# A change to a kernel

A Trainium2 kernel in Tile for eight cores. Each change is traced through the code before it is run; then its result is given, and at the end why.

## The kernel

This version passes the check below.

~~~python
import concourse.bass as bass
import concourse.tile as tile
from concourse import mybir
F32 = mybir.dt.float32
BF = mybir.dt.bfloat16
HF = mybir.dt.float16
I32 = mybir.dt.int32
ACTF = mybir.ActivationFunctionType
ALU = mybir.AluOpType
AX = mybir.AxisListType
NB = 4
S = 128
D = 128
T = NB * S
H = 16
def input_shard_spec():
    c = ("core_a", "core_b", "hbm")
    return {
        "x": (c, None, None),
        "ctx_1024": (c, None, None),
        "mask_BxS2_fk1": (c, None),
    }
def bc(ap, axis, n):
    a = ap.unsqueeze(axis)
    shape = list(a.shape)
    shape[axis] = n
    return a.to_broadcast(shape)
def kernel(tc, ins, outs):
    nc = tc.nc
    out = outs[0]
    DV, AC, PO, PE = nc.vector, nc.scalar, nc.gpsimd, nc.tensor
    with tc.sbuf_pool(name="const", bufs=1) as cp, tc.sbuf_pool(name="work", bufs=2) as wk, \
            tc.psum_pool(name="pa", bufs=5) as pap, tc.psum_pool(name="pm", bufs=1) as pmp, \
            tc.psum_pool(name="py", bufs=1) as pyp:
        def pa():
            return pap.tile([128, 512], F32, name="a", tag="a")
        def pm(hf=0, dtype=F32):
            return pmp.tile([128, 512 if dtype == F32 else 1024], dtype, name="m%d" % hf, tag="m%d" % hf)
        def py():
            return pyp.tile([128, 512], F32, name="y", tag="y")
        ctx_sb = cp.tile([128, NB, D], BF, name="ctx_sb")
        x_sb = cp.tile([128, NB, D], BF, name="x_sb")
        w0n = cp.tile([128, 4, D], BF, name="w0n")
        gate0n = cp.tile([32, D], BF, name="gate0n")
        bqk = cp.tile([128, 3], BF, name="bqk")
        mask = cp.tile([128, NB], BF, name="mask")
        maskq = cp.tile([128, 2, 2], BF, name="maskq")
        bo_row = cp.tile([1, D], BF, name="bo_row")
        ebias = cp.tile([128, 32], BF, name="ebias")
        wq1 = cp.tile([128, 1024], BF, name="wq1")
        wk1 = cp.tile([128, 1024], BF, name="wk1")
        wv1 = cp.tile([128, 1024], BF, name="wv1")
        wo1 = cp.tile([128, 8, D], BF, name="wo1")
        f_w1 = cp.tile([128, 3072], BF, name="f_w1")
        f_w3 = cp.tile([128, 3072], BF, name="f_w3")
        f_w2 = cp.tile([128, 8, 3, D], BF, name="f_w2")
        g1 = cp.tile([128, 8], BF, name="g1")
        m_w1 = cp.tile([128, 640], BF, name="m_w1")
        m_w3 = cp.tile([128, 640], BF, name="m_w3")
        m_w2 = cp.tile([128, 5, D], BF, name="m_w2")
        SY, SC, GP = nc.sync, nc.scalar, nc.gpsimd
        ident = cp.tile([128, 128], BF, name="ident")
        identh = cp.tile([128, 128], HF, name="identh")
        ones = cp.tile([128, 128], BF, name="ones")
        nhalf = cp.tile([128, 2], F32, name="nhalf")
        DV.memset(ones[:], 1.0)
        SY.dma_start(out=ctx_sb[:], in_=ins["ctx_1024"][:, :, :].rearrange("b s d -> s b d"))
        SC.dma_start(out=x_sb[:].rearrange("p (h i) d -> p h (i d)", h=2),
                     in_=ins["x"][:, :, :].flatten_outer_dims().rearrange("(h p i) d -> p h (i d)", h=2, i=2))
        PO.affine_select(out=ident[:], in_=ones[:], pattern=[[-1, 128]], compare_op=ALU.is_equal,
                         fill=0.0, base=0, channel_multiplier=1)
        SY.dma_start(out=w0n[:, 1, :], in_=ins["L0_xattn_Wk"][:, :])
        SC.dma_start(out=w0n[:, 0, :], in_=ins["L0_xattn_Wq"][:, :])
        SY.dma_start(out=bqk[:, 1:2], in_=ins["L0_xattn_bk"][:].unsqueeze(1))
        SC.dma_start(out=bqk[:, 0:1], in_=ins["L0_xattn_bq"][:].unsqueeze(1))
        SY.dma_start(out=w0n[:, 2, :], in_=ins["L0_xattn_Wv"][:, :])
        SC.dma_start(out=w0n[:, 3, :], in_=ins["L0_xattn_Wo"][:, :])
        GP.dma_start(out=bqk[:, 2:3], in_=ins["L0_xattn_bv"][:].unsqueeze(1))
        GP.dma_start(out=bo_row[:], in_=ins["L0_xattn_bo"][:].unsqueeze(0))
        GP.dma_start(out=mask[:], in_=ins["mask_BxS2_fk1"][:, :].rearrange("b s -> s b"))
        GP.dma_start(out=maskq[:], in_=ins["mask_BxS2_fk1"][:, :].flatten().rearrange("(h p i) -> p h i", h=2, i=2))
        GP.dma_start(out=ebias[:], in_=ins["L0_ffn_e_bias"][:].partition_broadcast(128))
        SY.dma_start(out=gate0n[:], in_=ins["L0_ffn_gate_w"][:, :])
        SY.dma_start(out=wk1[:], in_=ins["L1_xattn_Wk"][:, :])
        SY.dma_start(out=wv1[:], in_=ins["L1_xattn_Wv"][:, :])
        DV.memset(nhalf[:], -0.5)
        DV.tensor_copy(identh[:], ident[:])
        jmask = cp.tile([128, 4], F32, name="jmask")
        DV.tensor_reduce(out=jmask[:], in_=ident[:].rearrange("p (i j e) -> p j i e", i=4, j=4, e=8),
                         axis=AX.XY, op=ALU.add)
        half = 16 * 96
        for c in range(2):
            for w, k in ((f_w1, "w1"), (f_w3, "w3")):
                SY.dma_start(out=w[:, c * half:(c + 1) * half].rearrange("h (e i) -> h e i", e=16),
                             in_=ins["L0_ffn_" + k][16 * c:16 * (c + 1), :, :].rearrange("e h i -> h e i"))
            SY.dma_start(out=f_w2[:, 4 * c:4 * c + 4, :, :],
                         in_=ins["L0_ffn_w2"][16 * c:16 * (c + 1), :, :].flatten_outer_dims().rearrange("(eh p ih) h -> p eh ih h", eh=4, ih=3))
        SY.dma_start(out=wq1[:], in_=ins["L1_xattn_Wq"][:, :])
        SY.dma_start(out=wo1[:], in_=ins["L1_xattn_Wo"][:, :].rearrange("(c p) d -> p c d", p=128))
        SY.dma_start(out=g1[:], in_=ins["L1_ffn_gate_w"][:, :])
        SY.dma_start(out=m_w1[:, 0:512].rearrange("p (e i) -> p e i", e=8), in_=ins["L1_ffn_w1"][:, :, :].rearrange("e d h -> d e h"))
        SY.dma_start(out=m_w3[:, 0:512].rearrange("p (e i) -> p e i", e=8), in_=ins["L1_ffn_w3"][:, :, :].rearrange("e d h -> d e h"))
        SY.dma_start(out=m_w2[:, 0:4, :], in_=ins["L1_ffn_w2"][:, :, :].flatten_outer_dims().rearrange("(c p) d -> p c d", p=128))
        SY.dma_start(out=m_w1[:, 512:640], in_=ins["L1_ffn_ws1"][:, :])
        SY.dma_start(out=m_w3[:, 512:640], in_=ins["L1_ffn_ws3"][:, :])
        SY.dma_start(out=m_w2[:, 4, :], in_=ins["L1_ffn_ws2"][:, :])
        def transpose(out_, in_, p=128):
            PE.transpose(out_, in_, (ident if in_.dtype == BF else identh)[0:p, 0:p])
        xb = cp.tile([128, NB, D], F32, name="xb")
        x1 = cp.tile([128, NB, D], F32, name="x1")
        x2 = cp.tile([128, NB, D], F32, name="x2")
        x3 = cp.tile([128, NB, D], F32, name="x3")
        xo = cp.tile([128, NB, D], BF, name="xo")
        recs = cp.tile([128, 2, NB, H], F32, name="recs")
        k1T = cp.tile([128, 8, T], HF, name="k1T")
        v1 = cp.tile([128, NB, 1024], HF, name="v1")
        maskf = cp.tile([128, NB], F32, name="maskf")
        maskqf = cp.tile([128, 2, 2], F32, name="maskqf")
        def two(t, hf):
            return t[:, 2 * hf:2 * hf + 2, :].rearrange("p a b -> p (a b)")
        def layernorm_T(src, hf, perm=False, masked=False, evac=None):
            st = wk.tile([128, 2, 6], F32, name="st", bufs=3)
            mv = wk.tile([128, 2, 2], F32, name="mv", bufs=3)
            rstd = wk.tile([128, 2], F32, name="rstd", bufs=3)
            xh = wk.tile([128, 2, D], HF, name="xh", bufs=3)
            for i in range(2):
                DV.bn_stats(st[:, i, :], src[:, 2 * hf + i, :])
            for i in range(2):
                DV.bn_aggr(mv[:, i, :], st[:, i, :])
            DV.tensor_scalar(rstd[:], mv[:, :, 1], 1e-5, None, op0=ALU.add)
            PO.tensor_tensor(rstd[:], rstd[:], nhalf[:], op=ALU.pow)
            if masked:
                DV.tensor_tensor(rstd[:], rstd[:], maskqf[:, hf, :], op=ALU.mult)
            for i in range(2):
                DV.tensor_scalar(xh[:, i, :], src[:, 2 * hf + i, :], mv[:, i, 0:1], rstd[:, i:i + 1],
                                 op0=ALU.subtract, op1=ALU.mult)
            tp = pm(hf, HF)
            for i in range(2):
                transpose(tp[:, i * 128:(i + 1) * 128], xh[:, i, :])
            xT = wk.tile([128, 256], HF, name="xT", bufs=6)
            if perm:
                DV.tensor_copy(xT[:].rearrange("d (b i p) -> d i b p", b=2, i=2), tp[:, 0:256].rearrange("d (i b p) -> d i b p", b=2, i=2))
            else:
                DV.tensor_copy(xT[:], tp[:, 0:256])
            return xT
        w0T = cp.tile([128, 4, D], BF, name="w0T")
        gate0T = cp.tile([128, 32], BF, name="gate0T")
        ctxT = cp.tile([128, T], BF, name="ctxT")
        kb = cp.tile([128, T], HF, name="kb")
        km = cp.tile([128, 4, T], HF, name="km")
        v0 = cp.tile([128, NB, H, 9], HF, name="v0")
        bqkf = cp.tile([128, 2], F32, name="bqkf")
        bvr = cp.tile([128, 128], BF, name="bvr")
        bias_t = cp.tile([128, 128], F32, name="bias_t")
        sel0 = cp.tile([32, 8, 128], HF, name="sel0")
        sel1 = cp.tile([8, 4, 128], HF, name="sel1")
        ctxm = cp.tile([128, NB, D], BF, name="ctxm")
        ctxmT = cp.tile([128, T], BF, name="ctxmT")
        def pa16(dtype):
            return pap.tile([128, 1024], dtype, name="a", tag="a")
        def prelude():
            t = pa16(BF)
            for b in range(NB):
                transpose(t[:, b * 128:(b + 1) * 128], ctx_sb[:, b, :])
            AC.copy(ctxT[:], t[:, 0:512])
            xa = layernorm_T(x_sb, 0, perm=True)
            t = pa16(BF)
            for i in (1, 0, 2, 3):
                transpose(t[:, i * 128:(i + 1) * 128], w0n[:, i, :])
            DV.tensor_copy(w0T[:, 0:2, :].rearrange("p a b -> p (a b)"), t[:, 0:256])
            DV.tensor_copy(bqkf[:], bqk[:, 0:2])
            AC.copy(w0T[:, 2:4, :].rearrange("p a b -> p (a b)"), t[:, 256:512])
            kp = pa()
            PE.matmul(kp[:], lhsT=w0T[:, 1, :], rhs=ctxT[:], start=True, stop=True)
            q = [None, None]
            for hf in range(2):
                c = slice(256 * hf, 256 * hf + 256)
                if hf == 0:
                    AC.activation(kb[:, c], kp[:, c], ACTF.Identity, bias=bqkf[:, 1:2])
                    q[0] = qproj0(0, xa)
                    PO.memset(v0[:, :, :, 8:9], 1.0)
                    t = pa()
                    for b in range(NB):
                        PE.matmul(t[:, b * 128:(b + 1) * 128], lhsT=ctxT[:, b * 128:(b + 1) * 128], rhs=w0T[:, 2, :], start=True, stop=True)
                    AC.copy(v0[:, :, :, 0:8], t[:].rearrange("p (b h d) -> p b h d", b=NB, h=H))
                else:
                    AC.activation(kb[:, c], kp[:, c], ACTF.Identity, bias=bqkf[:, 1:2])
                    xb_ = layernorm_T(x_sb, 1, perm=True)
                for j in range(4):
                    DV.tensor_scalar(km[:, j, c], kb[:, c], jmask[:, j:j + 1], None, op0=ALU.mult)
            q[1] = qproj0(1, xb_)
            return q
        def prep_late():
            PO.tensor_tensor(bvr[:], ones[:], bqk[:, 2:3].to_broadcast([128, 128]), op=ALU.mult)
            t = pa()
            PE.matmul(t[:, 0:128], lhsT=bvr[:], rhs=w0T[:, 3, :], start=True, stop=False)
            PE.matmul(t[:, 0:128], lhsT=ones[0:1, :], rhs=bo_row[:], start=False, stop=True)
            DV.tensor_copy(bias_t[:], t[:, 0:128])
            for hf in range(2):
                h = slice(2 * hf, 2 * hf + 2)
                PO.tensor_tensor(xb[:, h, :], x_sb[:, h, :], bc(bias_t[:], 1, 2), op=ALU.add)
        def prep_kv():
            PO.tensor_copy(maskf[:], mask[:])
            PO.tensor_copy(maskqf[:], maskq[:])
            PO.tensor_copy(sel0[:].rearrange("e a (l i) -> e (a l) i", l=4), bc(ident[0:32, 0:32], 2, 32))
            PO.tensor_copy(sel1[:].rearrange("e a (l i) -> e (a l) i", l=2), bc(ident[0:8, 0:8], 2, 64))
            for b in range(NB):
                DV.tensor_scalar(ctxm[:, b, :], ctx_sb[:, b, :], maskf[:, b:b + 1], None, op0=ALU.mult)
            t = pa16(BF)
            for b in range(NB):
                transpose(t[:, b * 128:(b + 1) * 128], ctxm[:, b, :])
            transpose(t[:, 512:544], gate0n[:], 32)
            DV.tensor_copy(gate0T[:], t[:, 512:544])
            DV.tensor_copy(ctxmT[:], t[:, 0:512])
        last_exp = [None, None]
        silu_done = [None]
        def order(ins_, dep):
            if dep is not None:
                tc.add_manual_dep(ins_.ins, dep.ins.name, mybir.DependencyInfo(mybir.DependencyClass.NoSync, mybir.DependencyReason.DATA), reason="order")
        def softmax_num(heads, nrow, scale, slow, dep, layer):
            res = []
            if not slow:
                scs = [pa() for _ in heads]
                for j in range(4):
                    for sc, hs in zip(scs, heads):
                        q, k = hs[j]
                        PE.matmul(sc[:, j * 128:(j + 1) * 128], lhsT=k, rhs=q, start=True, stop=True)
                for sc in scs:
                    pt = wk.tile([128, 512], BF, name="pt", bufs=16)
                    e = AC.activation(pt[:], sc[:], ACTF.Exp, scale=scale)
                    order(e, dep)
                    last_exp[layer] = e
                    res.append(pt)
                return res
            for hs in heads:
                sc = pa()
                for j in range(4):
                    q, k = hs[j]
                    PE.matmul(sc[:, j * 128:(j + 1) * 128], lhsT=q, rhs=k, start=True, stop=True)
                mx = wk.tile([128, 4], F32, name="mx")
                DV.tensor_reduce(out=mx[:], in_=sc[:].rearrange("p (j k) -> p j k", j=4), axis=AX.X, op=ALU.max)
                DV.tensor_scalar(mx[:], mx[:], -scale, None, op0=ALU.mult)
                pn = wk.tile([128, 512], BF, name="pn")
                for j in range(4):
                    AC.activation(pn[:, j * 128:(j + 1) * 128], sc[:, j * 128:(j + 1) * 128], ACTF.Exp, scale=scale, bias=mx[:, j:j + 1])
                tp = pm(0, BF)
                for j in range(4):
                    transpose(tp[:, j * 128:(j + 1) * 128], pn[:, j * 128:(j + 1) * 128])
                pt = wk.tile([128, 512], BF, name="pt", bufs=16)
                DV.tensor_copy(pt[:], tp[:, 0:512])
                res.append(pt)
            return res
        def qproj0(hf, xT):
            qp = pm(hf)
            PE.matmul(qp[:, 0:256], lhsT=w0T[:, 0, :], rhs=xT[:], start=True, stop=True)
            qT = wk.tile([128, 256], HF, name="qT")
            DV.tensor_scalar(qT[:], qp[:, 0:256], bqkf[:, 0:1], None, op0=ALU.add)
            return qT
        def scores0(b, qT, slow=False):
            bi = b % 2
            heads = []
            for i in range(4):
                r = slice(32 * i, 32 * i + 32)
                heads.append([(qT[r, bi * 128:(bi + 1) * 128], km[r, j, b * 128:(b + 1) * 128]) for j in range(4)])
            return softmax_num(heads, 32, float(8.0 ** -0.5), slow, None, 0)
        def av0(hf, pts):
            op = pm(hf)
            for bi in range(2):
                b = 2 * hf + bi
                for h in range(H):
                    c = (h % 4) * 128
                    o = bi * 144 + h * 9
                    PE.matmul(op[:, o:o + 9], lhsT=pts[bi][h // 4][:, c:c + 128], rhs=v0[:, b, h, :], start=True, stop=True)
            ov = op[:, 0:288].rearrange("p (h d) -> p h d", d=9)
            rec = recs[:, 0, 2 * hf:2 * hf + 2, :].rearrange("p b h -> p (b h)")
            DV.reciprocal(rec, ov[:, :, 8])
            on = wk.tile([128, 256], HF, name="on")
            DV.tensor_tensor(on[:].rearrange("p (h d) -> p h d", d=8), ov[:, :, 0:8], bc(rec, 2, 8), op=ALU.mult)
            tp = pm(hf, HF)
            for bi in range(2):
                transpose(tp[:, bi * 128:(bi + 1) * 128], on[:, bi * 128:(bi + 1) * 128])
            oT = wk.tile([128, 256], HF, name="oT")
            DV.tensor_copy(oT[:].rearrange("d (i b p) -> d b i p", b=2, i=2), tp[:, 0:256].rearrange("d (b i p) -> d b i p", b=2, i=2))
            yp = pm(hf)
            for i in range(2):
                PE.matmul(yp[:, i * 128:(i + 1) * 128], lhsT=oT[:, i * 128:(i + 1) * 128], rhs=w0T[:, 3, :], start=True, stop=True)
            DV.tensor_tensor(two(x1, hf), yp[:, 0:256], two(xb, hf), op=ALU.add)
        def kv1_k(cs):
            for c in cs:
                t = pa()
                PE.matmul(t[:], lhsT=wk1[:, c * 128:(c + 1) * 128], rhs=ctxmT[:], start=True, stop=True)
                AC.copy(k1T[:, c, :], t[:])
        def kv1_v(bs):
            for b in bs:
                for i in range(2):
                    t = pa()
                    PE.matmul(t[:], lhsT=ctxmT[:, b * 128:(b + 1) * 128], rhs=wv1[:, i * 512:(i + 1) * 512], start=True, stop=True)
                    AC.mul(v1[:, b, i * 512:(i + 1) * 512], t[:], maskf[:, b:b + 1])
        def sigmoid(zp, n, name):
            th = wk.tile([128, 2, n], F32, name="th" + name)
            a = wk.tile([128, 2, 2, n], F32, name="sa" + name)
            r = wk.tile([128, 2, n], F32, name="sr" + name)
            AC.activation(th[:], zp, ACTF.Tanh, scale=0.125)
            AC.activation(a[:, 0], th[:], ACTF.Square, scale=1.0, bias=1.0)
            AC.activation(a[:, 1], th[:], ACTF.Square, scale=-1.0, bias=1.0)
            DV.tensor_tensor(a[:], a[:], a[:], op=ALU.mult)
            DV.tensor_tensor(r[:], a[:, 0], a[:, 1], op=ALU.add)
            DV.reciprocal(r[:], r[:])
            DV.tensor_tensor(r[:], r[:], a[:, 0], op=ALU.mult)
            return r
        def topk_weights(s, biased, n, k, name, scale=1.0):
            m8 = wk.tile([128, 2, 8], F32, name="m8" + name)
            rp = wk.tile([128, 2, n], F32, name="rp" + name)
            for i in range(2):
                DV.max(m8[:, i, :], biased[:, i, :])
            DV.memset(m8[:, :, k:8], 1e30)
            for i in range(2):
                DV.match_replace(out=rp[:, i, :], in_to_replace=m8[:, i, :], in_values=biased[:, i, :], imm_value=-1e30)
            sel = wk.tile([128, 2, n], F32, name="sl" + name)
            DV.scalar_tensor_tensor(sel[:], rp[:], -1e30, s[:], op0=ALU.is_le, op1=ALU.mult)
            sm = wk.tile([128, 2], F32, name="sm" + name)
            DV.tensor_reduce(out=sm[:], in_=sel[:], axis=AX.X, op=ALU.add)
            DV.reciprocal(sm[:], sm[:])
            cw = wk.tile([128, 2, n], HF, name="cw" + name)
            DV.tensor_tensor(cw[:], sel[:], bc(sm[:], 2, n), op=ALU.mult)
            return cw
        def ffn0_route(hf):
            xT = layernorm_T(x1, hf)
            rp = pm(hf)
            for i in range(2):
                PE.matmul(rp[:, i * 32:i * 32 + 32], lhsT=xT[:, i * 128:(i + 1) * 128], rhs=gate0T[:], start=True, stop=True)
            s = sigmoid(rp[:, 0:64].rearrange("p (a n) -> p a n", a=2), 32, "a")
            bia = wk.tile([128, 2, 32], F32, name="bia")
            DV.tensor_tensor(bia[:], s[:], bc(ebias[:], 1, 2), op=ALU.add)
            cw = topk_weights(s, bia, 32, 4, "a")
            tp = pm(hf, HF)
            for i in range(2):
                transpose(tp[0:32, i * 128:(i + 1) * 128], cw[:, i, :])
            cT = wk.tile([32, 256], HF, name="cT")
            DV.tensor_copy(cT[:], tp[0:32, 0:256])
            return xT, cT
        def cb0(cT):
            cb = wk.tile([128, 8, 256], HF, name="cb")
            for g in range(4):
                t = pa()
                for a in range(2):
                    PE.matmul(t[:, a * 256:(a + 1) * 256], lhsT=sel0[:, 2 * g + a, :], rhs=cT[:], start=True, stop=True)
                AC.copy(cb[:, 2 * g:2 * g + 2, :].rearrange("p a b -> p (a b)"), t[:])
            return cb
        def ffn0(hf, xT, cb, dep):
            yp = py()
            first = True
            for grp in range(4):
                tt = wk.tile([128, 6, 256], HF, name="tt", bufs=3)
                at = wk.tile([128, 6, 256], HF, name="at", bufs=3)
                for pr in range(3):
                    g, u = pa(), pa()
                    for t, w in ((g, f_w1), (u, f_w3)):
                        for ii in range(2):
                            idx = grp * 6 + pr * 2 + ii
                            eh, ih = idx // 3, idx % 3
                            PE.matmul(t[:, ii * 256:(ii + 1) * 256], lhsT=w[:, eh * 384 + ih:eh * 384 + ih + 382:3], rhs=xT[:], start=True, stop=True)
                    sg = wk.tile([128, 512], HF, name="sg", bufs=4)
                    e = AC.activation(sg[:], g[:], ACTF.Silu)
                    order(e, dep)
                    silu_done[0] = e
                    DV.tensor_tensor(tt[:, 2 * pr:2 * pr + 2, :].rearrange("p a b -> p (a b)"), u[:], sg[:], op=ALU.mult)
                for k, eng in ((0, PO), (1, DV)):
                    eng.tensor_tensor(at[:, 3 * k:3 * k + 3, :], tt[:, 3 * k:3 * k + 3, :], bc(cb[:, 2 * grp + k, :], 1, 3), op=ALU.mult)
                for k in range(6):
                    idx = grp * 6 + k
                    for i in range(2):
                        PE.matmul(yp[:, i * 128:(i + 1) * 128], lhsT=at[:, k, i * 128:(i + 1) * 128],
                                  rhs=f_w2[:, idx // 3, idx % 3, :], start=first, stop=(idx == 23), skip_group_check=True)
                        first = False
                yield
            DV.tensor_tensor(two(x2, hf), yp[:, 0:256], two(x1, hf), op=ALU.add)
        def qproj1(hf, xT):
            qT = wk.tile([128, 8, 256], HF, name="q1T")
            for c in range(4):
                t = pa()
                for i in range(2):
                    PE.matmul(t[:, i * 256:(i + 1) * 256], lhsT=wq1[:, (2 * c + i) * 128:(2 * c + i + 1) * 128], rhs=xT[:], start=True, stop=True)
                o = qT[:, 2 * c:2 * c + 2, :].rearrange("p a b -> p (a b)")
                if c % 2:
                    AC.copy(o, t[:])
                else:
                    DV.tensor_copy(o, t[:])
            return qT
        def scores1(b, qT, dep, slow=False):
            bi = b % 2
            pl = []
            for g in range(2):
                heads = []
                for ii in range(2):
                    r = slice(64 * ii, 64 * ii + 64)
                    heads.append([(qT[r, 4 * g + j, bi * 128:(bi + 1) * 128], k1T[r, 4 * g + j, b * 128:(b + 1) * 128]) for j in range(4)])
                pl.append(softmax_num(heads, 64, 0.125, slow, dep, 1))
            return pl
        def av1(b, pl, oT, slow=False):
            hf, bi = b // 2, b % 2
            def pt(h):
                return pl[h // 8][h % 2][:, ((h % 8) // 2) * 128:((h % 8) // 2) * 128 + 128]
            dp = pm(hf)
            for h in range(H):
                PE.matmul(dp[:, h:h + 1], lhsT=pt(h), rhs=mask[:, b:b + 1], start=True, stop=True)
            rec = recs[:, 1, b, :]
            if slow:
                z = wk.tile([128, H], F32, name="dz")
                DV.tensor_scalar(z[:], dp[:, 0:16], 0.0, None, op0=ALU.is_equal)
                DV.tensor_tensor(z[:], z[:], dp[:, 0:16], op=ALU.add)
                DV.reciprocal(rec, z[:])
            else:
                DV.reciprocal(rec, dp[:, 0:16])
            ops = []
            for g in range(2):
                op = pa()
                for h in range(8 * g, 8 * g + 8):
                    PE.matmul(op[:, (h % 8) * 64:(h % 8 + 1) * 64], lhsT=pt(h), rhs=v1[:, b, h * 64:(h + 1) * 64], start=True, stop=True)
                ops.append(op)
            tp = pm(hf, HF)
            for g in range(2):
                on = wk.tile([128, 512], HF, name="on1", bufs=3)
                DV.tensor_tensor(on[:].rearrange("p (h d) -> p h d", h=8), ops[g][:].rearrange("p (h d) -> p h d", h=8),
                                 bc(rec[:, 8 * g:8 * g + 8], 2, 64), op=ALU.mult)
                for c in range(4):
                    transpose(tp[:, (4 * g + c) * 128:(4 * g + c + 1) * 128], on[:, c * 128:(c + 1) * 128])
            for g in range(2):
                i_ = tp[:, g * 512:(g + 1) * 512].rearrange("d (c i p) -> d c i p", c=4, i=2)
                o_ = oT[:, 4 * g:4 * g + 4, :].rearrange("d c (i b p) -> d c i b p", i=2, b=2)[:, :, :, bi, :]
                if g == 0:
                    DV.tensor_copy(o_, i_)
                else:
                    AC.copy(o_, i_)
        def oT1():
            return wk.tile([128, 8, 256], HF, name="oT1")
        def wo1_proj(hf, oT):
            yp = pm(hf)
            for i in range(2):
                for c in range(8):
                    PE.matmul(yp[:, i * 128:(i + 1) * 128], lhsT=oT[:, c, i * 128:(i + 1) * 128], rhs=wo1[:, c, :], start=(c == 0), stop=(c == 7))
            DV.tensor_tensor(two(x3, hf), yp[:, 0:256], two(x2, hf), op=ALU.add)
        def ffn1_route(hf, xT):
            rp = pm(hf)
            for i in range(2):
                PE.matmul(rp[:, i * 8:i * 8 + 8], lhsT=xT[:, i * 128:(i + 1) * 128], rhs=g1[:], start=True, stop=True)
            s = sigmoid(rp[:, 0:16].rearrange("p (a n) -> p a n", a=2), 8, "b")
            cw = topk_weights(s, s, 8, 2, "b")
            tp = pm(hf, HF)
            for i in range(2):
                transpose(tp[0:8, i * 128:(i + 1) * 128], cw[:, i, :])
            cT = wk.tile([8, 256], HF, name="cT1")
            DV.tensor_copy(cT[:], tp[0:8, 0:256])
            return cT
        def cb1(cT):
            cb = wk.tile([128, 4, 256], HF, name="cb1")
            for c in range(2):
                t = pa()
                for a in range(2):
                    PE.matmul(t[:, a * 256:(a + 1) * 256], lhsT=sel1[:, 2 * c + a, :], rhs=cT[:], start=True, stop=True)
                AC.copy(cb[:, 2 * c:2 * c + 2, :].rearrange("p a b -> p (a b)"), t[:])
            return cb
        def ffn1_gu(xT):
            tt = wk.tile([128, 5, 256], HF, name="t1")
            for lo, hi in ((4, 5), (0, 2), (2, 4)):
                n = hi - lo
                w = n * 256
                g, u = pa(), pa()
                for t, wt in ((g, m_w1), (u, m_w3)):
                    for k in range(n):
                        j = lo + k
                        PE.matmul(t[:, k * 256:(k + 1) * 256], lhsT=wt[:, j * 128:(j + 1) * 128], rhs=xT[:], start=True, stop=True)
                th = wk.tile([128, 512], F32, name="th1", bufs=3)
                gh = wk.tile([128, 512], HF, name="gh1", bufs=3)
                AC.activation(th[:, 0:w], g[:, 0:w], ACTF.Tanh, scale=0.5)
                DV.scalar_tensor_tensor(gh[:, 0:w], th[:, 0:w], 1.0, g[:, 0:w], op0=ALU.add, op1=ALU.mult)
                DV.scalar_tensor_tensor(tt[:, lo:hi, :].rearrange("p a b -> p (a b)"), gh[:, 0:w], 0.5, u[:, 0:w], op0=ALU.mult, op1=ALU.mult)
            return tt
        def ffn1_out(hf, tt, cb):
            yp = py()
            at = wk.tile([128, 4, 256], HF, name="a1")
            first = True
            for lo, hi in ((4, 5), (0, 2), (2, 4)):
                src = tt
                if lo < 4:
                    src = at
                    DV.tensor_tensor(at[:, lo:hi, :], tt[:, lo:hi, :], cb[:, lo:hi, :], op=ALU.mult)
                for k in range(lo, hi):
                    for i in range(2):
                        PE.matmul(yp[:, i * 128:(i + 1) * 128], lhsT=src[:, k, i * 128:(i + 1) * 128], rhs=m_w2[:, k, :],
                                  start=first, stop=(k == 3), skip_group_check=True)
                        first = False
            DV.tensor_tensor(two(xo, hf), yp[:, 0:256], two(x3, hf), op=ALU.add)
        q = prelude()
        pA = [scores0(0, q[0]), scores0(1, q[0])]
        prep_late()
        pB = [scores0(2, q[1]), scores0(3, q[1])]
        l0 = last_exp[0]
        av0(0, pA)
        prep_kv()
        rA = ffn0_route(0)
        av0(1, pB)
        kv1_k(range(4))
        rB = ffn0_route(1)
        kv1_k(range(4, 8))
        kv1_v(range(2))
        cA = cb0(rA[1])
        fA = ffn0(0, rA[0], cA, l0)
        next(fA)
        next(fA)
        cB = cb0(rB[1])
        for _ in fA:
            pass
        fB = ffn0(1, rB[0], cB, l0)
        xqA = layernorm_T(x2, 0, perm=True, masked=True)
        next(fB)
        qA = qproj1(0, xqA)
        kv1_v(range(2, 4))
        for _ in fB:
            pass
        sd = silu_done[0]
        pl0 = scores1(0, qA, sd)
        xqB = layernorm_T(x2, 1, perm=True, masked=True)
        oA, oB = oT1(), oT1()
        pl1 = scores1(1, qA, sd)
        av1(0, pl0, oA)
        qB = qproj1(1, xqB)
        av1(1, pl1, oA)
        pl2 = scores1(2, qB, sd)
        wo1_proj(0, oA)
        pl3 = scores1(3, qB, sd)
        xfA = layernorm_T(x3, 0)
        av1(2, pl2, oB)
        cTA = ffn1_route(0, xfA)
        av1(3, pl3, oB)
        tA = ffn1_gu(xfA)
        wo1_proj(1, oB)
        xfB = layernorm_T(x3, 1)
        cA = cb1(cTA)
        ffn1_out(0, tA, cA)
        cTB = ffn1_route(1, xfB)
        tB = ffn1_gu(xfB)
        cB = cb1(cTB)
        ffn1_out(1, tB, cB)
        rf = recs[:].rearrange("p l b h -> p (l b h)")
        ok1 = cp.tile([128, 2 * NB * H], F32, name="ok1")
        ok = cp.tile([128, 1], F32, name="ok")
        okb = cp.tile([128, 1], BF, name="okb")
        DV.tensor_scalar(ok1[:], rf, 1e20, None, op0=ALU.is_le)
        DV.scalar_tensor_tensor(ok1[:], rf, 1e-30, ok1[:], op0=ALU.is_ge, op1=ALU.mult)
        DV.tensor_reduce(out=ok[:], in_=ok1[:], axis=AX.X, op=ALU.min)
        DV.tensor_copy(okb[:], ok[:])
        t = pm()
        PE.matmul(t[0:1, 0:1], lhsT=okb[:], rhs=ones[:, 0:1], start=True, stop=True)
        flag = cp.tile([1, 1], I32, name="flag")
        DV.tensor_copy(flag[:], t[0:1, 0:1])
        good = nc.values_load(flag[0:1, 0:1], min_val=0, max_val=128)
        with tc.If(good < 128):
            for hf in range(2):
                q_ = qproj0(hf, layernorm_T(x_sb, hf, perm=True))
                av0(hf, [scores0(2 * hf + bi, q_, slow=True) for bi in range(2)])
                x_, c_ = ffn0_route(hf)
                for _ in ffn0(hf, x_, cb0(c_), None):
                    pass
                q_ = qproj1(hf, layernorm_T(x2, hf, perm=True, masked=True))
                o_ = oT1()
                for b in (2 * hf, 2 * hf + 1):
                    av1(b, scores1(b, q_, None, slow=True), o_, slow=True)
                wo1_proj(hf, o_)
                x_ = layernorm_T(x3, hf)
                c_ = ffn1_route(hf, x_)
                ffn1_out(hf, ffn1_gu(x_), cb1(c_))
        every = cp.tile([128, 8, NB * D], BF, name="every")
        with tc.collective(replica_groups=[list(range(8))], shared_outs=[every[:]], sems=1) as cc:
            (recv,) = cc.sems
            cc.remote_dma_broadcast_einops(every[:], xo[:].rearrange("p a b -> p (a b)"), remote_sem=recv, repeat="R p f -> S p R f")
            cc.wait_inc(recv, 16, acquire=[every[:]])
        nc.sync.dma_start(out=out[:, :, :].flatten_outer_dims().rearrange("(r h p i) d -> p r h (i d)", r=8, h=2, i=2),
                          in_=every[:].rearrange("p r (h e) -> p r h e", h=2))
~~~

## The check

Each version is built for the chip and then run in the instruction-level simulator with its race detector on. The run must end, and the outputs must be finite and agree with the reference within bounds. A version can fail by a data race, a semaphore race, a deadlock, NaN or inf, wrong values, a read of memory that it has not written, or a refusal by the build. The simulator fills memory that was never written with NaN and refuses most reads of bytes that still belong to an earlier tile. Tile gives a tile its slot at its first write; tiles of one tag take their slots in the order in which the code first writes them, while other ready work may be reordered; a deadlock over slots is found when the kernel is built.

## Change 1, to the kernel above

~~~diff
--- before.py
+++ after.py
@@ -75,12 +75,12 @@
         SC.dma_start(out=bqk[:, 0:1], in_=ins["L0_xattn_bq"][:].unsqueeze(1))
         SY.dma_start(out=w0n[:, 2, :], in_=ins["L0_xattn_Wv"][:, :])
         SC.dma_start(out=w0n[:, 3, :], in_=ins["L0_xattn_Wo"][:, :])
-        GP.dma_start(out=bqk[:, 2:3], in_=ins["L0_xattn_bv"][:].unsqueeze(1))
-        GP.dma_start(out=bo_row[:], in_=ins["L0_xattn_bo"][:].unsqueeze(0))
-        GP.dma_start(out=mask[:], in_=ins["mask_BxS2_fk1"][:, :].rearrange("b s -> s b"))
-        GP.dma_start(out=maskq[:], in_=ins["mask_BxS2_fk1"][:, :].flatten().rearrange("(h p i) -> p h i", h=2, i=2))
-        GP.dma_start(out=ebias[:], in_=ins["L0_ffn_e_bias"][:].partition_broadcast(128))
+        SY.dma_start(out=mask[:], in_=ins["mask_BxS2_fk1"][:, :].rearrange("b s -> s b"))
+        SY.dma_start(out=bqk[:, 2:3], in_=ins["L0_xattn_bv"][:].unsqueeze(1))
+        SY.dma_start(out=bo_row[:], in_=ins["L0_xattn_bo"][:].unsqueeze(0))
         SY.dma_start(out=gate0n[:], in_=ins["L0_ffn_gate_w"][:, :])
+        SY.dma_start(out=ebias[:], in_=ins["L0_ffn_e_bias"][:].partition_broadcast(128))
+        SY.dma_start(out=maskq[:], in_=ins["mask_BxS2_fk1"][:, :].flatten().rearrange("(h p i) -> p h i", h=2, i=2))
         SY.dma_start(out=wk1[:], in_=ins["L1_xattn_Wk"][:, :])
         SY.dma_start(out=wv1[:], in_=ins["L1_xattn_Wv"][:, :])
         DV.memset(nhalf[:], -0.5)
@@ -93,6 +93,7 @@
             for w, k in ((f_w1, "w1"), (f_w3, "w3")):
                 SY.dma_start(out=w[:, c * half:(c + 1) * half].rearrange("h (e i) -> h e i", e=16),
                              in_=ins["L0_ffn_" + k][16 * c:16 * (c + 1), :, :].rearrange("e h i -> h e i"))
+        for c in range(2):
             SY.dma_start(out=f_w2[:, 4 * c:4 * c + 4, :, :],
                          in_=ins["L0_ffn_w2"][16 * c:16 * (c + 1), :, :].flatten_outer_dims().rearrange("(eh p ih) h -> p eh ih h", eh=4, ih=3))
         SY.dma_start(out=wq1[:], in_=ins["L1_xattn_Wq"][:, :])
@@ -171,7 +172,9 @@
             DV.tensor_copy(bqkf[:], bqk[:, 0:2])
             AC.copy(w0T[:, 2:4, :].rearrange("p a b -> p (a b)"), t[:, 256:512])
             kp = pa()
-            PE.matmul(kp[:], lhsT=w0T[:, 1, :], rhs=ctxT[:], start=True, stop=True)
+            for hf in range(2):
+                c = slice(256 * hf, 256 * hf + 256)
+                PE.matmul(kp[:, c], lhsT=w0T[:, 1, :], rhs=ctxT[:, c], start=True, stop=True)
             q = [None, None]
             for hf in range(2):
                 c = slice(256 * hf, 256 * hf + 256)
@@ -204,14 +207,15 @@
             PO.tensor_copy(maskqf[:], maskq[:])
             PO.tensor_copy(sel0[:].rearrange("e a (l i) -> e (a l) i", l=4), bc(ident[0:32, 0:32], 2, 32))
             PO.tensor_copy(sel1[:].rearrange("e a (l i) -> e (a l) i", l=2), bc(ident[0:8, 0:8], 2, 64))
-            for b in range(NB):
-                DV.tensor_scalar(ctxm[:, b, :], ctx_sb[:, b, :], maskf[:, b:b + 1], None, op0=ALU.mult)
+            PO.tensor_tensor(ctxm[:], ctx_sb[:], bc(mask[:], 2, D), op=ALU.mult)
             t = pa16(BF)
             for b in range(NB):
                 transpose(t[:, b * 128:(b + 1) * 128], ctxm[:, b, :])
             transpose(t[:, 512:544], gate0n[:], 32)
             DV.tensor_copy(gate0T[:], t[:, 512:544])
             DV.tensor_copy(ctxmT[:], t[:, 0:512])
+        tiny = cp.tile([128, 1], F32, name="tiny")
+        PO.memset(tiny[:], 0.0)
         last_exp = [None, None]
         silu_done = [None]
         def order(ins_, dep):
@@ -243,7 +247,7 @@
                 pn = wk.tile([128, 512], BF, name="pn")
                 for j in range(4):
                     AC.activation(pn[:, j * 128:(j + 1) * 128], sc[:, j * 128:(j + 1) * 128], ACTF.Exp, scale=scale, bias=mx[:, j:j + 1])
-                tp = pm(0, BF)
+                tp = pa16(BF)
                 for j in range(4):
                     transpose(tp[:, j * 128:(j + 1) * 128], pn[:, j * 128:(j + 1) * 128])
                 pt = wk.tile([128, 512], BF, name="pt", bufs=16)
@@ -263,14 +267,12 @@
                 r = slice(32 * i, 32 * i + 32)
                 heads.append([(qT[r, bi * 128:(bi + 1) * 128], km[r, j, b * 128:(b + 1) * 128]) for j in range(4)])
             return softmax_num(heads, 32, float(8.0 ** -0.5), slow, None, 0)
-        def av0(hf, pts):
-            op = pm(hf)
-            for bi in range(2):
-                b = 2 * hf + bi
-                for h in range(H):
-                    c = (h % 4) * 128
-                    o = bi * 144 + h * 9
-                    PE.matmul(op[:, o:o + 9], lhsT=pts[bi][h // 4][:, c:c + 128], rhs=v0[:, b, h, :], start=True, stop=True)
+        def av0(op, b, pts):
+            for h in range(H):
+                c = (h % 4) * 128
+                o = (b % 2) * 144 + h * 9
+                PE.matmul(op[:, o:o + 9], lhsT=pts[h // 4][:, c:c + 128], rhs=v0[:, b, h, :], start=True, stop=True)
+        def fin0(hf, op):
             ov = op[:, 0:288].rearrange("p (h d) -> p h d", d=9)
             rec = recs[:, 0, 2 * hf:2 * hf + 2, :].rearrange("p b h -> p (b h)")
             DV.reciprocal(rec, ov[:, :, 8])
@@ -324,8 +326,7 @@
             cw = wk.tile([128, 2, n], HF, name="cw" + name)
             DV.tensor_tensor(cw[:], sel[:], bc(sm[:], 2, n), op=ALU.mult)
             return cw
-        def ffn0_route(hf):
-            xT = layernorm_T(x1, hf)
+        def ffn0_route(hf, xT):
             rp = pm(hf)
             for i in range(2):
                 PE.matmul(rp[:, i * 32:i * 32 + 32], lhsT=xT[:, i * 128:(i + 1) * 128], rhs=gate0T[:], start=True, stop=True)
@@ -338,7 +339,7 @@
                 transpose(tp[0:32, i * 128:(i + 1) * 128], cw[:, i, :])
             cT = wk.tile([32, 256], HF, name="cT")
             DV.tensor_copy(cT[:], tp[0:32, 0:256])
-            return xT, cT
+            return cT
         def cb0(cT):
             cb = wk.tile([128, 8, 256], HF, name="cb")
             for g in range(4):
@@ -347,34 +348,36 @@
                     PE.matmul(t[:, a * 256:(a + 1) * 256], lhsT=sel0[:, 2 * g + a, :], rhs=cT[:], start=True, stop=True)
                 AC.copy(cb[:, 2 * g:2 * g + 2, :].rearrange("p a b -> p (a b)"), t[:])
             return cb
-        def ffn0(hf, xT, cb, dep):
-            yp = py()
-            first = True
-            for grp in range(4):
-                tt = wk.tile([128, 6, 256], HF, name="tt", bufs=3)
-                at = wk.tile([128, 6, 256], HF, name="at", bufs=3)
-                for pr in range(3):
-                    g, u = pa(), pa()
-                    for t, w in ((g, f_w1), (u, f_w3)):
-                        for ii in range(2):
-                            idx = grp * 6 + pr * 2 + ii
-                            eh, ih = idx // 3, idx % 3
-                            PE.matmul(t[:, ii * 256:(ii + 1) * 256], lhsT=w[:, eh * 384 + ih:eh * 384 + ih + 382:3], rhs=xT[:], start=True, stop=True)
-                    sg = wk.tile([128, 512], HF, name="sg", bufs=4)
-                    e = AC.activation(sg[:], g[:], ACTF.Silu)
-                    order(e, dep)
-                    silu_done[0] = e
-                    DV.tensor_tensor(tt[:, 2 * pr:2 * pr + 2, :].rearrange("p a b -> p (a b)"), u[:], sg[:], op=ALU.mult)
-                for k, eng in ((0, PO), (1, DV)):
-                    eng.tensor_tensor(at[:, 3 * k:3 * k + 3, :], tt[:, 3 * k:3 * k + 3, :], bc(cb[:, 2 * grp + k, :], 1, 3), op=ALU.mult)
-                for k in range(6):
-                    idx = grp * 6 + k
-                    for i in range(2):
-                        PE.matmul(yp[:, i * 128:(i + 1) * 128], lhsT=at[:, k, i * 128:(i + 1) * 128],
-                                  rhs=f_w2[:, idx // 3, idx % 3, :], start=first, stop=(idx == 23), skip_group_check=True)
-                        first = False
-                yield
+        def ffn0_gu(grp, xT, dep):
+            tt = wk.tile([128, 6, 256], HF, name="tt", bufs=6)
+            for pr in range(3):
+                g, u = pa(), pa()
+                for t, w in ((g, f_w1), (u, f_w3)):
+                    for ii in range(2):
+                        idx = grp * 6 + pr * 2 + ii
+                        eh, ih = idx // 3, idx % 3
+                        PE.matmul(t[:, ii * 256:(ii + 1) * 256], lhsT=w[:, eh * 384 + ih:eh * 384 + ih + 382:3], rhs=xT[:], start=True, stop=True)
+                sg = wk.tile([128, 512], HF, name="sg", bufs=4)
+                e = AC.activation(sg[:], g[:], ACTF.Silu)
+                order(e, dep)
+                silu_done[0] = e
+                DV.tensor_tensor(tt[:, 2 * pr:2 * pr + 2, :].rearrange("p a b -> p (a b)"), u[:], sg[:], op=ALU.mult)
+            return tt
+        def ffn0_out(hf, grp, yp, tt, cb, engs=None):
+            at = wk.tile([128, 6, 256], HF, name="at", bufs=4)
+            for k, eng in enumerate(engs or (PO, DV)):
+                eng.tensor_tensor(at[:, 3 * k:3 * k + 3, :], tt[:, 3 * k:3 * k + 3, :], bc(cb[:, 2 * grp + k, :], 1, 3), op=ALU.mult)
+            for k in range(6):
+                idx = grp * 6 + k
+                for i in range(2):
+                    PE.matmul(yp[:, i * 128:(i + 1) * 128], lhsT=at[:, k, i * 128:(i + 1) * 128],
+                              rhs=f_w2[:, idx // 3, idx % 3, :], start=(idx == 0 and i == 0), stop=(idx == 23), skip_group_check=True)
+        def ffn0_fin(hf, yp):
             DV.tensor_tensor(two(x2, hf), yp[:, 0:256], two(x1, hf), op=ALU.add)
+        def table(func, dep):
+            e = AC.activation(tiny[:], tiny[:], func)
+            order(e, dep)
+            return e
         def qproj1(hf, xT):
             qT = wk.tile([128, 8, 256], HF, name="q1T")
             for c in range(4):
@@ -444,8 +447,9 @@
             rp = pm(hf)
             for i in range(2):
                 PE.matmul(rp[:, i * 8:i * 8 + 8], lhsT=xT[:, i * 128:(i + 1) * 128], rhs=g1[:], start=True, stop=True)
-            s = sigmoid(rp[:, 0:16].rearrange("p (a n) -> p a n", a=2), 8, "b")
-            cw = topk_weights(s, s, 8, 2, "b")
+            z = rp[:, 0:16].rearrange("p (a n) -> p a n", a=2)
+            s = sigmoid(z, 8, "b")
+            cw = topk_weights(s, z, 8, 2, "b")
             tp = pm(hf, HF)
             for i in range(2):
                 transpose(tp[0:8, i * 128:(i + 1) * 128], cw[:, i, :])
@@ -492,38 +496,55 @@
                         first = False
             DV.tensor_tensor(two(xo, hf), yp[:, 0:256], two(x3, hf), op=ALU.add)
         q = prelude()
-        pA = [scores0(0, q[0]), scores0(1, q[0])]
+        p0 = scores0(0, q[0])
+        p1 = scores0(1, q[0])
         prep_late()
-        pB = [scores0(2, q[1]), scores0(3, q[1])]
-        l0 = last_exp[0]
-        av0(0, pA)
+        oA = pm(0)
+        av0(oA, 0, p0)
+        p2 = scores0(2, q[1])
+        av0(oA, 1, p1)
+        fin0(0, oA)
+        xA = layernorm_T(x1, 0)
+        p3 = scores0(3, q[1])
         prep_kv()
-        rA = ffn0_route(0)
-        av0(1, pB)
-        kv1_k(range(4))
-        rB = ffn0_route(1)
-        kv1_k(range(4, 8))
+        oB = pm(1)
+        av0(oB, 2, p2)
+        cTA = ffn0_route(0, xA)
+        av0(oB, 3, p3)
+        fin0(1, oB)
+        xB = layernorm_T(x1, 1)
+        kv1_k(range(8))
+        l0 = table(ACTF.Silu, last_exp[0])
+        tA = [ffn0_gu(0, xA, l0)]
+        cTB = ffn0_route(1, xB)
+        cbA = cb0(cTA)
+        tA.append(ffn0_gu(1, xA, l0))
+        yA = py()
+        ffn0_out(0, 0, yA, tA[0], cbA)
+        tA.append(ffn0_gu(2, xA, l0))
+        ffn0_out(0, 1, yA, tA[1], cbA)
+        tA.append(ffn0_gu(3, xA, l0))
+        ffn0_out(0, 2, yA, tA[2], cbA)
+        cbB = cb0(cTB)
+        tB = [ffn0_gu(0, xB, l0)]
+        ffn0_out(0, 3, yA, tA[3], cbA)
+        ffn0_fin(0, yA)
+        xqA = layernorm_T(x2, 0, perm=True, masked=True)
+        yB = py()
+        for g in range(1, 4):
+            tB.append(ffn0_gu(g, xB, l0))
+            ffn0_out(1, g - 1, yB, tB[g - 1], cbB)
+        sd = table(ACTF.Exp, silu_done[0])
+        qA = qproj1(0, xqA)
         kv1_v(range(2))
-        cA = cb0(rA[1])
-        fA = ffn0(0, rA[0], cA, l0)
-        next(fA)
-        next(fA)
-        cB = cb0(rB[1])
-        for _ in fA:
-            pass
-        fB = ffn0(1, rB[0], cB, l0)
-        xqA = layernorm_T(x2, 0, perm=True, masked=True)
-        next(fB)
-        qA = qproj1(0, xqA)
-        kv1_v(range(2, 4))
-        for _ in fB:
-            pass
-        sd = silu_done[0]
+        ffn0_out(1, 3, yB, tB[3], cbB)
         pl0 = scores1(0, qA, sd)
+        ffn0_fin(1, yB)
         xqB = layernorm_T(x2, 1, perm=True, masked=True)
         oA, oB = oT1(), oT1()
         pl1 = scores1(1, qA, sd)
         av1(0, pl0, oA)
+        kv1_v(range(2, 4))
         qB = qproj1(1, xqB)
         av1(1, pl1, oA)
         pl2 = scores1(2, qB, sd)
@@ -558,10 +579,16 @@
         with tc.If(good < 128):
             for hf in range(2):
                 q_ = qproj0(hf, layernorm_T(x_sb, hf, perm=True))
-                av0(hf, [scores0(2 * hf + bi, q_, slow=True) for bi in range(2)])
-                x_, c_ = ffn0_route(hf)
-                for _ in ffn0(hf, x_, cb0(c_), None):
-                    pass
+                o_ = pm(hf)
+                for b in (2 * hf, 2 * hf + 1):
+                    av0(o_, b, scores0(b, q_, slow=True))
+                fin0(hf, o_)
+                x_ = layernorm_T(x1, hf)
+                c_ = cb0(ffn0_route(hf, x_))
+                y_ = py()
+                for g in range(4):
+                    ffn0_out(hf, g, y_, ffn0_gu(g, x_, None), c_)
+                ffn0_fin(hf, y_)
                 q_ = qproj1(hf, layernorm_T(x2, hf, perm=True, masked=True))
                 o_ = oT1()
                 for b in (2 * hf, 2 * hf + 1):
~~~

### Trace

1. The hunks in order.
 - Loads: five small loads (`mask`, `bqk[:, 2:3]`, `bo_row`, `ebias`, `maskq`) move from `GP` to `SY`.
 - Loads: `f_w2` gets its own loop after `f_w1` and `f_w3`.
 - `kp` is produced by two matmuls of 256 columns.
 - `ctxm` comes from one Pool `tensor_tensor`; new const tile `tiny`.
 - The slow softmax transposes into `pa16(BF)` (tag `a`) instead of `pm(0, BF)`.
 - `av0` splits into `av0(op, b, pts)` and `fin0`; `ffn0_route` receives `xT`.
 - `ffn0` splits into `ffn0_gu` (`tt`, bufs 3 to 6), `ffn0_out` (`at`, bufs 3 to 4) and `ffn0_fin`; `table` is new.
 - `ffn1_route` ranks on PSUM logits `z`.
 - The main sequence and the `tc.If` branch are rewritten.

2. Loads. Does any moved load need the Pool queue? The Trainium skill (DMA page) ties casts and accumulates to GpSimd. The destinations are BF tiles. `bq`, `bk`, the weights, `ctx_1024` and `x` already go from SY or SC into BF tiles, so those sources are not cast. The DRAM dtypes of mask, bv, bo and e_bias are not printed; nothing printed sets them apart. The mask load writes 128 x 4 two-byte runs, 512 descriptors, far below 65,535 per engine. Each destination is a distinct region and every later reader is a tracked dependency. The `f_w2` loop keeps both slices, `0:4` and `4:8`.

3. `kp` halves: `kp[:, 0:256]` and then `kp[:, 256:512]`, both `start=True`, in one bank. The second clears the first's written bits, but nothing accumulates onto either half, so the data stay. ScalarE may read half 0 while PE wants half 1 of the same bank; Tile serializes same-bank accesses of two engines within a tensor. No fault.

4. `ctxm`: `bc(mask[:], 2, D)` is [128,4] to [128,4,128], matching `ctx_sb` [s,b,d], and `mask` holds [s,b]. All are SBUF, legal for Pool. `maskf` is still written by `prep_kv` for `kv1_v`, and `maskqf` for the masked layernorms.

5. Space. Tags at 32-byte granularity: const tiles sum to 84,384 bytes per partition, including `every` 8192, `f_*` 18432, `k1T` and `v1` 16384, and the four x tiles 8192. Work: `pt` 16384, `tt` 6 x 3072 = 18432, `at` 4 x 3072 = 12288, `cb`, `q1T` and `oT1` 8192 each, `th1` 6144, `t1` 5120, others; total 118,784. The sum is 203,168 bytes against about 208 KiB, so about 9,600 bytes remain. PSUM is unchanged: 5 + 1 + 1 + 1 = 8 banks.

6. Single-slot tags `m0` and `m1`. Could the long-lived `oA = pm(0)` or `oB = pm(1)` block a tile that its own completion needs? On m0, after the prelude: `oA` written by `av0(oA, 0, p0)` and `av0(oA, 1, p1)`. Between them stands `scores0(2, q[1])`, whose fast path uses tag `a` only. Then `fin0(0, oA)` reads `op` in reciprocal and multiply before `tp = pm(hf, HF)` is written; next `yp`, the layernorm and the route. On m1: `qp` of `q[1]`, then `oB` with b=2. Before b=3 comes `ffn0_route(0, xA)`, which uses m0 only. Then `fin0(1, oB)`. No tile of either tag is first written inside another's open life.

7. The same question in the `tc.If` branch: `o_ = pm(hf)`, av0 for the first b, then slow scores for the second b. With the old `pm(0, BF)`, hf=0 would have needed m0 while `o_` was live. The hunk `tp = pa16(BF)` takes tag `a`: one `sc` and one `tp` per head group, within 5. Closed by that line.

8. Multi-slot tags. `pt`: p0 to p3 take 4 x 4 = 16; layer 1 takes another 16 as each is released by av0, whose matmuls are all traced before `pl0`. `tt`: tA takes 4, tB[0] the fifth, tB[1] the sixth. tB[2] reuses tA[0], whose last readers are the multiplies of `ffn0_out(0, 0, ...)`, traced earlier. tB[3] reuses tA[1], likewise read. `at` 4: the fifth write needs the matmuls of the first. Tag `a` (5): fast scores take four, freed by Exp; `g, u` take two, freed by Silu and multiply. `cb` 2: `cbA`, `cbB`. `xT` 6: xB stays held while xqA is the third after the prelude pair. Tag `y`: `yB` is first written in `ffn0_out(1, 0, ...)`, after `ffn0_fin(0, yA)`. All earlier readers precede in code order, so no cycle appears.

9. `ffn0_out` accumulation: `start=(idx == 0 and i == 0)` only. By the PSUM page of the Trainium skill, that clears the bank's bits. i=1 idx 0 overwrites and sets its columns; idx 1 to 23 add. Four calls with grp 0 to 3 cover idx 0, 6, 12, 18 through 23. Pool and DVE each make half of `at`, yet matmuls on the same columns overlap and stay ordered. The weights index `2 * grp + k` equals idx // 3.

10. `table`: `tiny` is memset by Pool, then activated in place; Silu(0)=0, Exp(0)=1, finite. `order` adds edges only to earlier ScalarE instructions: Silu after `l0` after `last_exp[0]`, and Exp after `sd` after `silu_done[0]`. `last_exp[0]` is set by `scores0(3, ...)`, already traced.

11. Ranking on `z`. DVE `max` and `match_replace` read PSUM; `m8` and `rp` are SBUF. The PSUM page bars two PSUM tensor inputs, and the MATCH_VALUE_LOAD pair is excepted; only `in_values` is PSUM here. ScalarE's Tanh also reads that bank, and Tile orders it. Sigmoid is increasing, so the top two agree; `sel` multiplies by `s`. `tp = pm(hf, HF)` follows `cw`, after the last read of `z`.

12. Producers before readers. `xb` is written in `prep_late`, before `fin0`. `gate0T` is written in `prep_kv`, before `ffn0_route(0, xA)`. `ctxmT` precedes `kv1_k(range(8))`, which fills k1T before scores1. `kv1_v(range(2))` precedes av1(0) and av1(1); `kv1_v(range(2, 4))` precedes av1(2). `x2` of each half is finished before its masked layernorm. In the fallback, `fin0` writes x1 before its layernorm, and `ffn0_fin` writes x2 before its reader.

13. Weighing. No certain fault emerged. The riskiest new access is `oB` held across other work in the one-slot m1 tag, with its fallback twin; `tp = pa16(BF)` and the hf=0 route close it. Residual doubt lies in the unseen dtypes of the moved loads and the builder's acceptance of `z`. The forecast is a pass.

Verdict before the run: it passes the check (chance of passing: 84 in 100).

### Result

The version passed the check.

## Why change 1 passed

A near version deadlocked:

~~~text
concourse.bass_interp.DeadlockException: Deadlock detected!
Tile m0_1818 (needed by I-1819, InstMatmult from kernel.py::109) is waiting for a slot of tag 'm0' (without tag= or offset=, a tile's tag is its name) of pool 'pm' (bufs=1); all of that tag's slots are held by m0_1708.
Tile pn_1853 (needed by I-1854, InstActivation from kernel.py::249) is waiting for a slot of tag 'pn' (without tag= or offset=, a tile's tag is its name) of pool 'work' (bufs=2); all of that tag's slots are held by pn_1813, pn_1833.
If the tiles on a line above must be live at the same time, raise bufs= for their tag or give some of them another tag.
[cut]
~~~

From that version to this one:

~~~diff
--- before.py
+++ after.py
@@ -248,5 +248,5 @@
                 for j in range(4):
                     AC.activation(pn[:, j * 128:(j + 1) * 128], sc[:, j * 128:(j + 1) * 128], ACTF.Exp, scale=scale, bias=mx[:, j:j + 1])
-                tp = pm(0, BF)
+                tp = pa16(BF)
                 for j in range(4):
                     transpose(tp[:, j * 128:(j + 1) * 128], pn[:, j * 128:(j + 1) * 128])
~~~

The weakest place is the `tc.If` arm. It now fills `o_ = pm(hf)` with `av0(o_, b, scores0(b, q_, slow=True))`, one block at a time. For `hf` = 0 the first `av0` gives `o_` the only slot of tag `m0`. It stays live through the second block's slow scores, until `fin0(hf, o_)` reads it. `tp = pa16(BF)` keeps those scores out of `m0`: tag `a` has 5 slots and a head group needs one `sc` and one `tp`.

The near version differs only in `tp = pm(0, BF)`. Its message says `m0_1818`, needed by a matmult, waits for the slot held by `m0_1708`: the second block's first `tp`, and `o_`. The ids fit the code, where a head group takes 20, as the `pn` ids show: after `o_` at 1708 come four groups and 16 `av0` matmuls, so the next group begins at 1805, its `pn` is 1813 and its `tp` is 1818. `o_` cannot be released before `av0` on the second block, which needs that `tp`. The `pn` line follows: `pn_1813` and `pn_1833` await their transposes, so `pn_1853` gets no slot.

The original kernel also had `tp = pm(0, BF)`. There `av0` received both blocks' scores as a list, so every `tp` was done before `op` was first written. For `hf` = 1, `o_` sits in `m1`, so the clash is at `hf` = 0 only.

The rule, slot at first write with first writes of a tag in code order, is stated with the check; the message shows a tile that waits for its slot when an instruction needs it.

The trace in hindsight. The forecast was right. Step 7 decided it: it found `o_` live in `m0` at `hf` = 0 during the second block's slow scores and closed the doubt with `tp = pa16(BF)`. The near version's deadlock confirms the first half, and this version's pass the second. The space sums recount: 84,384 + 118,784 = 203,168 bytes, leaving about 9,600 of about 208 KiB. The doubts left open in steps 2 and 13, the DRAM dtypes of the moved loads and the builder's acceptance of `z` in PSUM, rested on unprinted facts; the pass settles them for the build and the simulator. No run on a chip is shown, and whether the `tc.If` arm was executed is not shown.

To carry over. When a change makes an accumulator tile of a one-slot tag live across a helper call, check which tags that helper first writes, in the rarely taken arm too, because Tile finds the slot deadlock when it builds.
